# A change to a kernel

A Trainium2 kernel in raw Bass. Each change is traced through the code before it is run; then its result is given, and at the end why.

## The inputs

From the reference program:

~~~python
kernel_name = 'mk_xattn_ffn_d1_seqx_r4_4c352e'
~~~

The reference program's inputs, by name, type and shape:

~~~text
x: float32 [4, 512, 512]
ctx_1024: float32 [4, 512, 256]
L0_xattn_Wq: float32 [128, 256]
L0_xattn_bq: float32 [128]
L0_xattn_Wk: float32 [128, 256]
L0_xattn_bk: float32 [128]
L0_ffn_W_up: float32 [512, 512]
L0_ffn_W_down: float32 [512, 512]
L0_ffn_W_gate: float32 [8, 512]
L0_ffn_W_expert: float32 [512, 512]
~~~

## The kernel

This version passes the check below. Parts that the changes do not touch are left out, as marked.

~~~python
from contextlib import ExitStack
import concourse.bass as bass
from concourse import mybir
ALU = mybir.AluOpType
ACT = mybir.ActivationFunctionType
AX = mybir.AxisListType
F32 = mybir.dt.float32
PART = mybir.dt.float16
P = 128
W_SCALE = 2.0**4
EPS = 1e-5
def build(nc, x, xT, ctxT, WqkbT, WupT, WdownT, Wexpg, out):
    B, _, LT, D = x.shape
    KT = D // P
    L = LT * P
    CT = ctxT.shape[2]
    H = (WqkbT.shape[1] - 2) // (2 * CT)
    E = Wexpg.shape[1] // KT - D
    A_SCALE = float(D)
    assert D == L and H == P and E == 8 and B == 4 and LT == 4 and CT == 2
    es = ExitStack()
    def sb(name, shape, dt=F32):
        return es.enter_context(nc.sbuf_tensor(name, shape, dt))
    def bank(name):
        return es.enter_context(nc.psum_tensor(name, [P, 512], F32))
    def sem(name):
        return es.enter_context(nc.semaphore(name))
    with es:
        x_sb = sb("x_sb", [P, LT, D])
        xT_sb = sb("xT_sb", [P, KT, L])
        xT_hi = sb("xT_hi", [P, KT, L], PART)
        xT_lo = sb("xT_lo", [P, KT, L], PART)
        ctx_sb = [sb(f"ctx_sb{i}", [P, CT, L]) for i in range(2)]
        ctx_hi = [sb(f"ctx_hi{i}", [P, CT, L], PART) for i in range(2)]
        ctx_lo = [sb(f"ctx_lo{i}", [P, CT, L], PART) for i in range(2)]
# ... lines 36 to 43 left out
        yT = sb("yT", [P, 2 * KT, L], PART)
# ... lines 45 to 50 left out
        wqk_hi = sb("wqk_hi", [P, CT, 2, H], PART)
        wqk_lo = sb("wqk_lo", [P, CT, 2, H], PART)
# ... lines 53 to 55 left out
        wexp = wexpg[:, 0:KT * D].rearrange("p (k d) -> p k d", k=KT)
        wgate = wexpg[:, KT * D:KT * (D + E)].rearrange("p (k e) -> p k e", k=KT)
        wexp_hi = sb("wexp_hi", [P, KT, D], PART)
        wexp_lo = sb("wexp_lo", [P, KT, D], PART)
# ... lines 60 to 94 left out
        ctx_in = [sem(f"ctx_in{i}") for i in range(2)]
        xT0b_in = sem("xT0b_in")
        x_in, xT_in = sem("x_in"), sem("xT_in")
        wqk_in = sem("wqk_in")
        wup_in, wexp_in, wdown_in = sem("wup_in"), sem("wexp_in"), sem("wdown_in")
        out_stored = [sem(f"out_stored{t}") for t in range(LT)]
        zeros_ready, constants_ready = sem("zeros_ready"), sem("constants_ready")
        bias_ready = sem("bias_ready")
        wqk_hi_ready, wqk_split = sem("wqk_hi_ready"), sem("wqk_split")
        wgate_scaled, wgate_hi_ready, wgate_split = sem("wgate_scaled"), sem("wgate_hi_ready"), sem("wgate_split")
        wexp_scaled, wexp_hi_ready, wexp_split = sem("wexp_scaled"), sem("wexp_hi_ready"), sem("wexp_split")
        wup_hi_ready, wup_split = sem("wup_hi_ready"), sem("wup_split")
        wdown_scaled, wdown_hi_ready, wdown_split = sem("wdown_scaled"), sem("wdown_hi_ready"), sem("wdown_split")
        ctx0a_hi_ready, ctx0b_hi_ready, ctx1_hi_ready = (
            sem("ctx0a_hi_ready"), sem("ctx0b_hi_ready"), sem("ctx1_hi_ready"))
        ctx_hi_ready, ctx_split = sem("ctx_hi_ready"), sem("ctx_split")
        xT0b_hi_ready = sem("xT0b_hi_ready")
        xT_hi_ready, xT_split = sem("xT_hi_ready"), sem("xT_split")
        proj0_ready, proj_ready = sem("proj0_ready"), sem("proj_ready")
        qk0_hi_ready, qk0_split = sem("qk0_hi_ready"), sem("qk0_split")
        qk_hi_ready, qk_split = sem("qk_hi_ready"), sem("qk_split")
        energy_ready = sem("energy_ready")
        max_ready, neg_max_ready = sem("max_ready"), sem("neg_max_ready")
# ... lines 118 to 125 left out
        mix_ready = sem("mix_ready")
# ... lines 127 to 138 left out
        expert_ready, base_ready = sem("expert_ready"), sem("base_ready")
        up_ready, hT_hi_ready, hT_split = sem("up_ready"), sem("hT_hi_ready"), sem("hT_split")
        down_ready, out_ready = sem("down_ready"), sem("out_ready")
        def proj_bank(b, i):
            return big[i] if b == 0 else big[6 + i] if b == 1 else big[4 + i]
        def energy_bank(b, m):
            return big[m] if b == 0 and m >= 2 else big[4 + m]
        def turned_bank(m):
            return big[4 + m % 2]
        def low(t):
            return big[t]
        def high(t):
            return big[4 + t]
        gate_bank = big[3]
        first_parts = ((1, slice(0, L), proj_bank(0, 1)), (0, slice(0, P), big[3]), (0, slice(P, L), proj_bank(0, 0)))
        TURNED_Y = 2
        def nth_sent(b, t):
            return b * LT + t + 1 - TURNED_Y
        def times_sent(b, t):
            return b + (t >= TURNED_Y)
        halves = (slice(0, KT // 2), slice(KT // 2, KT))
        def down_parts(b, t):
            if b == B - 1 and t == LT - 1:
                return (slice(0, D // 2), high(t)), (slice(D // 2, D // 2 + P), low(0)), (slice(D - P, D), low(1))
            return ((slice(0, D), high(t)),)
        block = es.enter_context(nc.Block())
        @block.sync
        def _(sp):
            def load_ctx(b):
                if b >= 2:
                    sp.wait_ge(ctx_split, (b - 1) * CT)
                sp.dma_start(ctx_sb[b % 2][:], ctxT[b]).then_inc(ctx_in[b % 2], 16)
            def load_x(b):
                if b >= 1:
                    sp.wait_ge(x2_ready, b * LT)
                sp.dma_start(x_sb[:], x[b]).then_inc(x_in, 16)
            def load_xT(b):
                sp.wait_ge(xT_split, b * 2)
                sp.dma_start(xT_sb[:], xT[b]).then_inc(xT_in, 16)
            def turn_attn(b):
                sp.wait_ge(mix_ready, b * LT)
                for m in range(KT):
                    sp.wait_ge(attn_split, (b - 1) * KT + m + 1)
                    sp.dma_start_transpose(attnT[:, :, m * P:(m + 1) * P], attn[:, m, :]).then_inc(attnT_in, 16)
            def turn_y(b):
                if b >= 1:
                    sp.wait_ge(expert_ready, b * LT)
                for t in range(LT) if b >= 1 else range(TURNED_Y, LT):
                    sp.wait_ge(y_split, nth_sent(b, t))
                    sp.dma_start_transpose(yT[:, :, t * P:(t + 1) * P], y_hl[:, t, :]).then_inc(yT_in[t], 16)
            def store(b, tiles):
                for t in tiles:
                    for h, (cols, _) in enumerate(down_parts(b, t)):
                        sp.wait_ge(out_ready, b * LT + t + h + 1)
                        sp.dma_start(out[b, :, t, cols], base[:, t, cols]).then_inc(out_stored[t], 16)
            sp.dma_start(wqkb[:], WqkbT).then_inc(wqk_in, 16)
            load_ctx(1)
            sp.dma_start(xT_sb[:, halves[0], :], xT[0][:, halves[0], :]).then_inc(xT_in, 16)
            sp.dma_start(xT_sb[:, halves[1], :], xT[0][:, halves[1], :]).then_inc(xT0b_in, 16)
            load_x(0)
            sp.dma_start(wexpg[:], Wexpg).then_inc(wexp_in, 16)
            sp.dma_start(wup[:], WupT).then_inc(wup_in, 16)
            load_xT(1)
            sp.dma_start(wdown[:], WdownT).then_inc(wdown_in, 16)
            for b in range(B - 1):
                turn_y(b)
                load_x(b + 1)
                if b + 2 < B:
                    load_ctx(b + 2)
                turn_attn(b + 1)
                if b + 2 < B:
                    load_xT(b + 2)
                store(b, (0, 1, 2, 3) if b < B - 2 else (0, 1))
            turn_y(B - 1)
            store(B - 2, (2, 3))
            store(B - 1, (0, 1, 2, 3))
            for t in range(LT):
                sp.wait_ge(out_stored[t], (B + 2 * (t == LT - 1)) * 16)
        @block.tensor
        def _(pe):
            def product(bank_out, lhs_hi, lhs_lo, rhs_hi, rhs_lo, n):
                for k in range(n):
                    pe.matmul(bank_out, lhs_hi(k), rhs_hi(k), start=(k == 0), stop=False)
                    pe.matmul(bank_out, lhs_hi(k), rhs_lo(k), start=False, stop=False)
                    mm = pe.matmul(bank_out, lhs_lo(k), rhs_hi(k), start=False, stop=(k == n - 1))
                return mm
            def project(b):
                pe.wait_ge(ctx_split, b * CT + CT)
                hi, lo = ctx_hi[b % 2], ctx_lo[b % 2]
                for i in range(2):
                    pe.wait_ge(out_ready, (b - 2) * LT + i + 1)
                    product(proj_bank(b, i)[:], lambda c: wqk_hi[:, c, i, :], lambda c: wqk_lo[:, c, i, :],
                            lambda c: hi[:, c, :], lambda c: lo[:, c, :], CT).then_inc(proj_ready, 1)
            def project_second_high(i):
                pe.wait_ge(ctx1_hi_ready, 1)
                for c in range(CT):
                    pe.matmul(proj_bank(1, i)[:], wqk_hi[:, c, i, :], ctx_hi[1][:, c, :], start=(c == 0), stop=False)
                    pe.matmul(proj_bank(1, i)[:], wqk_lo[:, c, i, :], ctx_hi[1][:, c, :], start=False, stop=False)
            def project_second_low():
                pe.wait_ge(ctx_split, 2 * CT)
                for i in range(2):
                    for c in range(CT):
                        mm = pe.matmul(proj_bank(1, i)[:], wqk_hi[:, c, i, :], ctx_lo[1][:, c, :],
                                       start=False, stop=(c == CT - 1))
                    mm.then_inc(proj_ready, 1)
            def energies(b, tiles):
                pe.wait_ge(qk_split, b * 2)
                for m in tiles:
                    if b == 1:
                        pe.wait_ge(turned_split, KT)
                    else:
                        pe.wait_ge(out_ready, (b - 2) * LT + m + 1)
                    rows = slice(m * P, m * P + P)
                    product(energy_bank(b, m)[:], lambda k: qk_hi[:, 0, rows], lambda k: qk_lo[:, 0, rows],
                            lambda k: qk_hi[:, 1, :], lambda k: qk_lo[:, 1, :], 1).then_inc(energy_ready, 1)
            def project_first():
                def part(n, w, x, c, first=False, last=False):
                    i, cols, to = first_parts[n]
                    return pe.matmul(to[:, cols], w[:, c, i, :], x[:, c, cols], start=first, stop=last)
                hi, lo = ctx_hi[0], ctx_lo[0]
                pe.wait_ge(ctx0a_hi_ready, 1)
                pe.wait_ge(wqk_hi_ready, 1)
                for n in range(3):
                    part(n, wqk_hi, hi, 0, first=True)
                pe.wait_ge(ctx0b_hi_ready, 1)
                part(0, wqk_hi, hi, 1)
                pe.wait_ge(wqk_split, 1)
                for c in range(CT):
                    part(0, wqk_lo, hi, c)
                for n in (1, 2):
                    part(n, wqk_hi, hi, 1)
                pe.wait_ge(ctx_split, 1)
                part(0, wqk_hi, lo, 0)
                for n in (1, 2):
                    part(n, wqk_lo, hi, 0)
                pe.wait_ge(ctx_split, CT)
                part(0, wqk_hi, lo, 1, last=True).then_inc(proj0_ready, 1)
                for n in (1, 2):
                    part(n, wqk_lo, hi, 1)
                    part(n, wqk_hi, lo, 0)
                    part(n, wqk_hi, lo, 1, last=True).then_inc(proj0_ready, 1)
            def energies_first():
                def high_part(m):
                    pe.matmul(energy_bank(0, m)[:], qk_hi[:, 0, m * P:m * P + P], qk_hi[:, 1, :], start=True, stop=False)
                def low_parts(m):
                    rows = slice(m * P, m * P + P)
                    pe.matmul(energy_bank(0, m)[:], qk_hi[:, 0, rows], qk_lo[:, 1, :], start=False, stop=False)
                    pe.matmul(energy_bank(0, m)[:], qk_lo[:, 0, rows], qk_hi[:, 1, :],
                              start=False, stop=True).then_inc(energy_ready, 1)
                pe.wait_ge(qk0_hi_ready, 2)
                high_part(0)
                pe.wait_ge(qk0_split, 2)
                low_parts(0)
                pe.wait_ge(qk0_hi_ready, 3)
                for m in range(1, KT):
                    high_part(m)
                pe.wait_ge(qk0_split, 3)
                for m in range(1, KT):
                    low_parts(m)
            def turn_first(m):
                pe.wait_ge(attn_ready, m + 1)
                if m >= 2:
                    pe.wait_ge(turned_split, m - 1)
                for k in range(KT):
                    mm = pe.transpose(turned_bank(m)[:, k * P:(k + 1) * P], ex[:, m, k * P:(k + 1) * P], identity[:])
                mm.then_inc(turned_ready, 1)
            def turn_y_first(t):
                pe.wait_ge(y_ready, t + 1)
                for k in range(KT):
                    mm = pe.transpose(low(t)[:, k * P:(k + 1) * P], y[:, t, k * P:(k + 1) * P], identity[:])
                mm.then_inc(y_turned, 1)
            def mix_product(t, cols):
                rows = slice(t * P, t * P + P)
                return product(low(t)[:, cols], lambda k: xT_hi[:, k, rows], lambda k: xT_lo[:, k, rows],
                               lambda k: attnT[:, k, cols], lambda k: attnT[:, KT + k, cols], KT)
            def mix_first(tiles):
                pe.wait_ge(turned_split, KT)
                for t in tiles:
                    mix_product(t, slice(2 * P, D)).then_inc(mix_ready, 1)
            def mix(b, tiles):
                pe.wait_ge(attnT_in, b * KT * 16)
                pe.wait_ge(xT_split, b * 2 + 2)
                for t in tiles:
                    pe.wait_ge(base_ready, (b - 1) * LT + t + 1)
                    mix_product(t, slice(0, D)).then_inc(mix_ready, 1)
            def expert(b, tiles):
                if b == 0:
                    pe.wait_ge(wexp_split, KT)
                for t in tiles:
                    if times_sent(b, t):
                        pe.wait_ge(yT_in[t], times_sent(b, t) * 16)
                    else:
                        pe.wait_ge(y_turned_split, t + 1)
                    pe.wait_ge(x2_ready, b * LT + t + 1)
                    if t == LT - 1:
                        pe.wait_ge(logits_ready, b + 1)
                    rows = slice(t * P, t * P + P)
                    product(low(t)[:], lambda k: yT[:, k, rows], lambda k: yT[:, KT + k, rows],
                            lambda k: wexp_hi[:, k, :], lambda k: wexp_lo[:, k, :], KT).then_inc(expert_ready, 1)
            def gates(b, tiles):
                if b == 0:
                    pe.wait_ge(wgate_split, 1)
                pe.wait_ge(x2_ready, b * LT + LT)
                if tiles[-1] == LT - 1:
                    pe.wait_ge(yT_in[LT - 1], times_sent(b, LT - 1) * 16)
                for t in tiles:
                    rows = slice(t * P, t * P + P)
                    g = gate_bank[:, t * 2 * E:(t + 1) * 2 * E]
                    for k in range(KT):
                        pe.matmul(g, yT[:, k, rows], wgate_hl[:, k, :, :].rearrange("p a e -> p (a e)"),
                                  start=(k == 0), stop=False)
                        mm = pe.matmul(g[:, 0:E], yT[:, KT + k, rows], wgate_hl[:, k, 0, :],
                                       start=False, stop=(k == KT - 1))
                if tiles[-1] == LT - 1:
                    mm.then_inc(gate_ready, 1)
            def up(b):
                if b == 0:
                    pe.wait_ge(wup_split, KT)
                for f in range(KT):
                    if b < B - 1:
                        pe.wait_ge(exp_ready, (b + 1) * KT + f + 1)
                    else:
                        pe.wait_ge(out_ready, (b - 1) * LT + f + 1)
                    rows = slice(f * P, f * P + P)
                    product(high(f)[:], lambda k: wup_hi[:, k, rows], lambda k: wup_lo[:, k, rows],
                            lambda k: yT[:, k, :], lambda k: yT[:, KT + k, :], KT).then_inc(up_ready, 1)
            def down(b, tiles):
                if b == 0:
                    pe.wait_ge(wdown_split, KT)
                pe.wait_ge(hT_split, b * KT + KT)
                for t in tiles:
                    rows = slice(t * P, t * P + P)
                    for cols, to in down_parts(b, t):
                        if to is low(0):
                            pe.wait_ge(base_ready, b * LT + 1)
                        elif to is low(1):
                            pe.wait_ge(base_ready, b * LT + 2)
                        product(to[:, cols], lambda k: hT_hi[:, k, rows], lambda k: hT_lo[:, k, rows],
                                lambda k: wdown_hi[:, k, cols], lambda k: wdown_lo[:, k, cols], KT).then_inc(down_ready, 1)
            def keep_warm(bank_out, n):
                for _ in range(n):
                    pe.matmul(bank_out[:], zeros[:, 0:P], zeros[:], start=True, stop=True)
            pe.wait_ge(zeros_ready, 1)
            keep_warm(high(0), 10)
            project_first()
            project_second_high(0)
            energies_first()
            project_second_high(1)
            pe.wait_ge(constants_ready, 2)
            turn_first(0)
            project_second_low()
            pe.wait_ge(xT_hi_ready, 1)
            pe.wait_ge(xT0b_hi_ready, 1)
            pe.wait_ge(turned_hi_ready, 1)
            for t in range(2):
                for k in range(KT):
                    pe.matmul(low(t)[:, 0:P], xT_hi[:, k, t * P:(t + 1) * P], attnT[:, k, 0:P], start=(k == 0), stop=False)
            turn_first(1)
            pe.wait_ge(turned_split, 1)
            for t in range(2):
                for k in range(KT):
                    pe.matmul(low(t)[:, 0:P], xT_hi[:, k, t * P:(t + 1) * P], attnT[:, KT + k, 0:P], start=False, stop=False)
            pe.wait_ge(xT_split, 2)
            for t in range(2):
# ... lines 403 to 447 left out
        def _(act):
            def ctx_high(b):
                act.wait_ge(ctx_in[b % 2], 16 * (b // 2 + 1))
                if b == 2:
                    act.wait_ge(proj0_ready, 3)
                else:
                    act.wait_ge(proj_ready, (b - 2) * 2)
                nc.scalar.copy(ctx_hi[b % 2][:], ctx_sb[b % 2][:]).then_inc(ctx_hi_ready, 1)
            def xT_high(b):
                act.wait_ge(xT_in, b * 16 + 16)
                if b >= 1:
                    act.wait_ge(mix_ready, b * LT)
                for h in halves if b >= 1 else halves[:1]:
                    nc.scalar.copy(xT_hi[:, h, :], xT_sb[:, h, :]).then_inc(xT_hi_ready, 1)
            def qk_high_first():
                for n, (i, cols, at) in enumerate(first_parts):
                    act.wait_ge(proj0_ready, n + 1)
                    nc.scalar.activation(qk_hi[:, i, cols], at[:, cols], ACT.Identity,
                                         bias=bias_scaled[:, i:i + 1]).then_inc(qk0_hi_ready, 1)
            def qk_high(b):
                act.wait_ge(energy_ready, b * KT)
                for i in range(2):
                    act.wait_ge(proj_ready, (b - 1) * 2 + i + 1)
                    nc.scalar.activation(qk_hi[:, i, :], proj_bank(b, i)[:], ACT.Identity,
                                         bias=bias_scaled[:, i:i + 1]).then_inc(qk_hi_ready, 1)
            def exps(b, m):
                act.wait_ge(neg_max_ready, b * KT + m + 1)
                if b == 1:
                    act.wait_ge(turned_ready, m + 1)
                if b >= 2:
                    act.wait_ge(attn_split, (b - 2) * KT + m + 1)
                nc.scalar.activation(ex[:, m, :], energy_bank(b, m)[:], ACT.Exp, bias=neg_max[:, b, m:m + 1],
                                     scale=1 / W_SCALE**2, accum_out=row_sum[:, b, m:m + 1]).then_inc(exp_ready, 1)
            def normalize_first(m):
                act.wait_ge(row_inv_ready, m + 1)
                nc.scalar.mul(ex[:, m, :], ex[:, m, :], row_inv[:, 0, m:m + 1]).then_inc(attn_ready, 1)
            def turned_high(m):
                act.wait_ge(turned_ready, m + 1)
                nc.scalar.mul(attnT[:, 0:KT, m * P:(m + 1) * P], turned_bank(m)[:].rearrange("p (k c) -> p k c", k=KT),
                              A_SCALE).then_inc(turned_hi_ready, 1)
            def attn_high(b, m):
                act.wait_ge(row_scale_ready, b)
                if b >= 2:
                    act.wait_ge(attnT_in, (b - 1) * KT * 16)
                nc.scalar.mul(attn[:, m, 0:D], ex[:, m, :], row_scale[:, b, m:m + 1]).then_inc(attn_hi_ready, 1)
            def centre(b, t):
                n = b * LT + t
                act.wait_ge(var2_ready, 2 * n + 2)
                nc.scalar.activation(x2[:, t, :], x2[:, t, :], ACT.Identity, bias=neg_mean2[:, b, t:t + 1]).then_inc(x2_centred, 1)
                act.wait_ge(x2_centred, n + 1)
                act.wait_ge(rstd2_ready, n + 1)
            def norm_first(t):
                centre(0, t)
                nc.scalar.mul(y[:, t, :], x2[:, t, :], rstd2[:, 0, t:t + 1]).then_inc(y_ready, 1)
            def norm(b, t):
                centre(b, t)
                if b >= 1 and times_sent(b - 1, t):
                    act.wait_ge(yT_in[t], times_sent(b - 1, t) * 16)
                nc.scalar.mul(y_hl[:, t, 0:D], x2[:, t, :], rstd2[:, b, t:t + 1]).then_inc(y_hi_ready, 1)
            def y_turned_high(t):
                act.wait_ge(y_turned, t + 1)
                nc.scalar.copy(yT[:, 0:KT, t * P:(t + 1) * P],
                               low(t)[:].rearrange("p (k c) -> p k c", k=KT)).then_inc(y_turned_hi, 1)
            def shift_x2(b, t):
                act.wait_ge(shift2_ready, b + 1)
                if times_sent(b, t):
                    act.wait_ge(y_split, nth_sent(b, t))
                nc.scalar.activation(x2[:, t, :], x2[:, t, :], ACT.Identity, bias=shift2[:, b, t:t + 1]).then_inc(x2_shifted, 1)
            def gate_exp(b):
                act.wait_ge(top_diff_ready, b + 1)
                nc.scalar.activation(top_exp[:, b, :, :], top_diff[:, b, :, :], ACT.Exp,
                                     scale=1 / W_SCALE).then_inc(top_exp_ready, 1)
            def relu_high(b, f):
                act.wait_ge(up_ready, b * KT + f + 1)
                if b >= 1:
                    act.wait_ge(down_ready, b * LT)
                nc.scalar.activation(hT_hi[:, f, :], high(f)[:], ACT.Relu).then_inc(hT_hi_ready, 1)
            def weight_scale(arrived, w, scaled):
                act.wait_ge(arrived, 16)
                nc.scalar.mul(w, w, W_SCALE).then_inc(scaled, 1)
            def weight_high(arrived, hi, w, ready):
                act.wait_ge(arrived, 16)
                nc.scalar.mul(hi, w, W_SCALE).then_inc(ready, 1)
            def weight_round(scaled, n, hi, w, ready):
                act.wait_ge(scaled, n)
                nc.scalar.copy(hi, w).then_inc(ready, 1)
            nc.scalar.dma_start(ctx_sb[0][:], ctxT[0]).then_inc(ctx_in[0], 16)
            act.wait_ge(wqk_in, 16)
            nc.scalar.mul(wqk_hi[:], wqk, W_SCALE).then_inc(wqk_hi_ready, 1)
            nc.scalar.mul(bias_scaled[:], bias, W_SCALE).then_inc(bias_ready, 1)
            act.wait_ge(ctx_in[0], 16)
            nc.scalar.copy(ctx_hi[0][:, 1, :], ctx_sb[0][:, 1, :]).then_inc(ctx0b_hi_ready, 1)
            act.wait_ge(bias_ready, 1)
            qk_high_first()
            xT_high(0)
            exps(0, 0)
            normalize_first(0)
            exps(0, 1)
            turned_high(0)
            normalize_first(1)
            exps(0, 2)
            turned_high(1)
            exps(0, 3)
# ... lines 551 to 554 left out
            qk_high(1)
            weight_round(wexp_scaled, 1, wexp_hi[:, 0, :], wexp[:, 0, :], wexp_hi_ready)
            weight_round(wexp_scaled, 2, wexp_hi[:, 1, :], wexp[:, 1, :], wexp_hi_ready)
            weight_round(wexp_scaled, KT, wexp_hi[:, halves[1], :], wexp[:, halves[1], :], wexp_hi_ready)
# ... lines 559 to 600 left out
        def _(dve):
            def qk_low_first():
                for n, (i, cols, at) in enumerate(first_parts):
                    dve.wait_ge(qk0_hi_ready, n + 1)
                    nc.vector.scalar_tensor_tensor(out=qk_lo[:, i, cols], in0=at[:, cols],
                                                   scalar=bias_scaled[:, i:i + 1], in1=qk_hi[:, i, cols],
                                                   op0=ALU.add, op1=ALU.subtract).then_inc(qk0_split, 1)
            def qk_low(b):
                for i in range(2):
                    dve.wait_ge(qk_hi_ready, (b - 1) * 2 + i + 1)
                    nc.vector.scalar_tensor_tensor(out=qk_lo[:, i, :], in0=proj_bank(b, i)[:],
                                                   scalar=bias_scaled[:, i:i + 1], in1=qk_hi[:, i, :],
                                                   op0=ALU.add, op1=ALU.subtract).then_inc(qk_split, 1)
            def maxima(b, m):
                dve.wait_ge(energy_ready, b * KT + m + 1)
                nc.vector.tensor_reduce(row_max[:, b, m:m + 1], energy_bank(b, m)[:], AX.X, ALU.max).then_inc(max_ready, 1)
                dve.wait_ge(max_ready, b * KT + m + 1)
                nc.vector.tensor_scalar(neg_max[:, b, m:m + 1], row_max[:, b, m:m + 1], -1 / W_SCALE**2, None,
                                        ALU.mult).then_inc(neg_max_ready, 1)
            def inverse_first(m):
                dve.wait_ge(exp_ready, m + 1)
                nc.vector.reciprocal(row_inv[:, 0, m:m + 1], row_sum[:, 0, m:m + 1]).then_inc(row_inv_ready, 1)
            def inverse_sums(b):
                dve.wait_ge(exp_ready, b * KT + KT)
                nc.vector.reciprocal(row_inv[:, b, :], row_sum[:, b, :]).then_inc(row_inv_ready, 1)
                dve.wait_ge(row_inv_ready, KT + b)
                nc.vector.tensor_scalar(row_scale[:, b, :], row_inv[:, b, :], A_SCALE, None,
                                        ALU.mult).then_inc(row_scale_ready, 1)
            def turned_low(m):
                dve.wait_ge(turned_hi_ready, m + 1)
                cols = slice(m * P, (m + 1) * P)
                nc.vector.scalar_tensor_tensor(out=attnT[:, KT:2 * KT, cols],
                                               in0=turned_bank(m)[:].rearrange("p (k c) -> p k c", k=KT),
                                               scalar=A_SCALE, in1=attnT[:, 0:KT, cols],
                                               op0=ALU.mult, op1=ALU.subtract).then_inc(turned_split, 1)
            def attn_low(b, m):
                dve.wait_ge(attn_hi_ready, (b - 1) * KT + m + 1)
                nc.vector.scalar_tensor_tensor(out=attn[:, m, D:2 * D], in0=ex[:, m, :], scalar=row_scale[:, b, m:m + 1],
                                               in1=attn[:, m, 0:D], op0=ALU.mult, op1=ALU.subtract).then_inc(attn_split, 1)
            def statistics1(b, tiles):
                dve.wait_ge(x_in, b * 16 + 16)
                for t in tiles:
                    nc.vector.bn_stats(stats1[:, b, t, :], x_sb[:, t, :]).then_inc(stats1_ready, 1)
            def variance1(b):
                for t in range(LT):
                    dve.wait_ge(stats1_ready, b * LT + t + 1)
                    nc.vector.bn_aggr(mean_var1[:, b, t, :], stats1[:, b, t, :]).then_inc(mean1_ready, 1)
                dve.wait_ge(mean1_ready, b * LT + LT)
                nc.vector.tensor_scalar(var1[:, b, :], mean_var1[:, b, :, 1], EPS, A_SCALE**2,
                                        ALU.add, ALU.mult).then_inc(var1_ready, 1)
                nc.vector.tensor_scalar(neg_mean1[:, b, :], mean_var1[:, b, :, 0], -A_SCALE, None,
                                        ALU.mult).then_inc(var1_ready, 1)
            def residual(b, t):
                n = b * LT + t + 1
                dve.wait_ge(mix_ready, n)
                if t == 0:
                    dve.wait_ge(rstd1_ready, b + 1)
# ... lines 658 to 670 left out
            def y_low(b, t):
                dve.wait_ge(y_hi_ready, nth_sent(b, t))
                nc.vector.scalar_tensor_tensor(out=y_hl[:, t, D:2 * D], in0=x2[:, t, :], scalar=rstd2[:, b, t:t + 1],
                                               in1=y_hl[:, t, 0:D], op0=ALU.mult, op1=ALU.subtract).then_inc(y_split, 1)
            def y_turned_low(t):
                dve.wait_ge(y_turned_hi, t + 1)
                cols = slice(t * P, (t + 1) * P)
                nc.vector.tensor_tensor(yT[:, KT:2 * KT, cols], low(t)[:].rearrange("p (k c) -> p k c", k=KT),
                                        yT[:, 0:KT, cols], ALU.subtract).then_inc(y_turned_split, 1)
            def weight_low(hi_ready, lo, w, hi, ready):
                dve.wait_ge(hi_ready, 1)
                for k in range(KT):
                    nc.vector.scalar_tensor_tensor(out=lo[:, k, :], in0=w[:, k, :], scalar=W_SCALE, in1=hi[:, k, :],
                                                   op0=ALU.mult, op1=ALU.subtract).then_inc(ready, 1)
            def gate_top(b):
                dve.wait_ge(gate_ready, b + 1)
                nc.vector.tensor_reduce(logits[:, b, :, :], gate_bank[:, 0:LT * 2 * E].rearrange("p (t a e) -> p t e a", t=LT, a=2),
                                        AX.X, ALU.add).then_inc(logits_ready, 1)
                dve.wait_ge(logits_ready, b + 1)
                for t in range(LT):
                    nc.vector.max(top[:, b, t, :], logits[:, b, t, :]).then_inc(top_ready, 1)
                dve.wait_ge(top_ready, b * LT + LT)
                nc.vector.tensor_tensor(top_diff[:, b, :, :], top[:, b, :, 0:2], top[:, b, :, 0:1].to_broadcast([P, LT, 2]),
                                        ALU.subtract).then_inc(top_diff_ready, 1)
            def gate_route(b):
                dve.wait_ge(top_exp_ready, b + 1)
                nc.vector.tensor_reduce(top_sum[:, b, :], top_exp[:, b, :, :], AX.X, ALU.add).then_inc(top_sum_ready, 1)
                dve.wait_ge(top_sum_ready, b + 1)
                nc.vector.reciprocal(top_inv[:, b, :], top_sum[:, b, :]).then_inc(top_inv_ready, 1)
                dve.wait_ge(top_inv_ready, b + 1)
                nc.vector.scalar_tensor_tensor(out=top_prob[:, b, :, :], in0=top_exp[:, b, :, :], scalar=1 / W_SCALE,
                                               in1=top_inv[:, b, :].unsqueeze(2).to_broadcast([P, LT, 2]),
                                               op0=ALU.mult, op1=ALU.mult).then_inc(top_prob_ready, 1)
                dve.wait_ge(top_prob_ready, b + 1)
                nc.vector.tensor_reduce(route[:, b, :], top_prob[:, b, :, :], AX.X, ALU.add).then_inc(route_ready, 1)
            def add_expert(b, t):
                dve.wait_ge(route_ready, b + 1)
                dve.wait_ge(expert_ready, b * LT + t + 1)
                dve.wait_ge(x2_shifted, b * LT + t + 1)
                if b >= 1:
                    dve.wait_ge(out_stored[t], b * 16)
                nc.vector.scalar_tensor_tensor(out=base[:, t, :], in0=low(t)[:], scalar=route[:, b, t:t + 1], in1=x2[:, t, :],
                                               op0=ALU.mult, op1=ALU.add).then_inc(base_ready, 1)
            def relu_low(b, f):
                dve.wait_ge(hT_hi_ready, b * KT + f + 1)
                nc.vector.scalar_tensor_tensor(out=hT_lo[:, f, :], in0=high(f)[:], scalar=0.0, in1=hT_hi[:, f, :],
                                               op0=ALU.max, op1=ALU.subtract).then_inc(hT_split, 1)
            def finish(b, t):
                dve.wait_ge(base_ready, b * LT + t + 1)
                for h, (cols, to) in enumerate(down_parts(b, t)):
                    dve.wait_ge(down_ready, b * LT + t + h + 1)
                    nc.vector.scalar_tensor_tensor(out=base[:, t, cols], in0=to[:, cols], scalar=1 / W_SCALE**2,
                                                   in1=base[:, t, cols], op0=ALU.mult, op1=ALU.add).then_inc(out_ready, 1)
            nc.vector.memset(zeros[:], 0.0).then_inc(zeros_ready, 1)
            dve.wait_ge(ctx_in[0], 16)
            nc.vector.tensor_copy(ctx_hi[0][:, 0, :], ctx_sb[0][:, 0, :]).then_inc(ctx0a_hi_ready, 1)
            dve.wait_ge(wqk_hi_ready, 1)
            nc.vector.scalar_tensor_tensor(out=wqk_lo[:], in0=wqk, scalar=W_SCALE, in1=wqk_hi[:],
                                           op0=ALU.mult, op1=ALU.subtract).then_inc(wqk_split, 1)
            dve.wait_ge(ctx0a_hi_ready, 1)
            nc.vector.tensor_tensor(ctx_lo[0][:, 0, :], ctx_sb[0][:, 0, :], ctx_hi[0][:, 0, :], ALU.subtract).then_inc(ctx_split, 1)
            dve.wait_ge(ctx0b_hi_ready, 1)
            nc.vector.tensor_tensor(ctx_lo[0][:, 1, :], ctx_sb[0][:, 1, :], ctx_hi[0][:, 1, :], ALU.subtract).then_inc(ctx_split, 1)
            dve.wait_ge(ctx_in[1], 16)
            nc.vector.tensor_copy(ctx_hi[1][:], ctx_sb[1][:]).then_inc(ctx1_hi_ready, 1)
            dve.wait_ge(bias_ready, 1)
            qk_low_first()
            maxima(0, 0)
            dve.wait_ge(xT0b_in, 16)
            nc.vector.tensor_copy(xT_hi[:, halves[1], :], xT_sb[:, halves[1], :]).then_inc(xT0b_hi_ready, 1)
            inverse_first(0)
            maxima(0, 1)
            maxima(0, 2)
            inverse_first(1)
            maxima(0, 3)
            turned_low(0)
            statistics1(0, (0,))
            inverse_first(2)
            turned_low(1)
            inverse_first(3)
            statistics1(0, (1, 2, 3))
# ... lines 752 to 761 left out
            for b in range(B):
# ... lines 763 to 805 left out
                if b != B - 2:
                    finish(b, 2)
                    finish(b, 3)
        @block.gpsimd
        def _(pool):
            nc.gpsimd.memset(identity[:], 0.0).then_inc(constants_ready, 1)
            pool.wait_ge(constants_ready, 1)
            nc.gpsimd.affine_select(out=identity[:], in_=identity[:], compare_op=ALU.not_equal, fill=1.0, base=0,
                                    pattern=[[-1, P]], channel_multiplier=1).then_inc(constants_ready, 1)
            nc.gpsimd.memset(minus_half[:], -0.5).then_inc(constants_ready, 1)
            pool.wait_ge(constants_ready, 3)
            def ctx_low(b, tiles):
                if b == 1:
                    pool.wait_ge(ctx1_hi_ready, 1)
                else:
                    pool.wait_ge(ctx_hi_ready, b - 1)
                for c in tiles:
                    nc.gpsimd.tensor_tensor(ctx_lo[b % 2][:, c, :], ctx_sb[b % 2][:, c, :], ctx_hi[b % 2][:, c, :],
                                            ALU.subtract).then_inc(ctx_split, 1)
            def xT_low(b):
                for h, half in enumerate(halves):
                    if b == 0:
                        pool.wait_ge(xT0b_hi_ready, 1)
                        pool.wait_ge(xT_hi_ready, 1)
                    else:
                        pool.wait_ge(xT_hi_ready, b * 2 + h)
                    nc.gpsimd.tensor_tensor(xT_lo[:, half, :], xT_sb[:, half, :], xT_hi[:, half, :],
                                            ALU.subtract).then_inc(xT_split, 1)
            def power1(b):
                pool.wait_ge(var1_ready, b * 2 + 2)
                nc.gpsimd.tensor_tensor(rstd1[:, b, :], var1[:, b, :], minus_half[:], ALU.pow).then_inc(rstd1_ready, 1)
                pool.wait_ge(rstd1_ready, b + 1)
                nc.gpsimd.tensor_tensor(shift1[:, b, :], neg_mean1[:, b, :], rstd1[:, b, :], ALU.mult).then_inc(shift1_ready, 1)
            def power2(b, t):
                n = b * LT + t + 1
                pool.wait_ge(var2_ready, 2 * n - 1)
                nc.gpsimd.tensor_tensor(rstd2[:, b, t:t + 1], var2[:, b, t:t + 1], minus_half[:, 0:1], ALU.pow).then_inc(rstd2_ready, 1)
            def total_shift(b):
                pool.wait_ge(shift1_ready, b + 1)
                pool.wait_ge(var2_ready, 2 * (b * LT + LT))
                nc.gpsimd.tensor_tensor(shift2[:, b, :], shift1[:, b, :], neg_mean2[:, b, :], ALU.subtract).then_inc(shift2_ready, 1)
            def weight_scale(arrived, w, tiles, scaled):
                pool.wait_ge(arrived, 16)
                for k in tiles:
                    nc.gpsimd.tensor_scalar(w[:, k, :], w[:, k, :], W_SCALE, None, ALU.mult).then_inc(scaled, 1)
            def weight_low(hi_ready, n, lo, w, hi, tiles, ready):
                pool.wait_ge(hi_ready, n)
                for k in tiles:
                    nc.gpsimd.tensor_tensor(lo[:, k, :], w[:, k, :], hi[:, k, :], ALU.subtract).then_inc(ready, 1)
            ctx_low(1, range(CT))
            xT_low(0)
            weight_scale(wexp_in, wexp, range(KT), wexp_scaled)
            power1(0)
            weight_low(wexp_hi_ready, 2, wexp_lo, wexp, wexp_hi, (0, 1), wexp_split)
            power2(0, 0)
            weight_low(wexp_hi_ready, 3, wexp_lo, wexp, wexp_hi, (2,), wexp_split)
            power2(0, 1)
            weight_low(wexp_hi_ready, 3, wexp_lo, wexp, wexp_hi, (3,), wexp_split)
            power2(0, 2)
            pool.wait_ge(wgate_hi_ready, 1)
            nc.gpsimd.tensor_tensor(wgate_hl[:, :, 1, :], wgate, wgate_hl[:, :, 0, :], ALU.subtract).then_inc(wgate_split, 1)
            power2(0, 3)
            total_shift(0)
            weight_scale(wdown_in, wdown, range(KT), wdown_scaled)
            weight_low(wdown_hi_ready, 1, wdown_lo, wdown, wdown_hi, range(KT), wdown_split)
            for b in range(1, B):
                xT_low(b)
                power1(b)
                if b + 1 < B:
                    ctx_low(b + 1, range(CT))
                for t in range(LT):
                    power2(b, t)
                total_shift(b)
def kernel(**inputs):
    import numpy as np
    import concourse.bacc as bacc
    from concourse.bass_utils import run_bass_kernel_spmd
    def tiled(a, rows, cols):
        return np.ascontiguousarray(a.reshape(rows, P, cols).transpose(1, 0, 2))
    x = np.asarray(inputs["x"])
    ctx = np.asarray(inputs["ctx_1024"])
    B, L, D = x.shape
    C = ctx.shape[2]
# ... lines 889 to 893 left out
        "ctxT": np.stack([tiled(ctx[b].T, C // P, L) for b in range(B)]),
# ... lines 895 to 904 left out
    args = [nc.dram_tensor(f"in_{name}", a.shape, mybir.dt.from_np(a.dtype), kind="ExternalInput").ap()
            for name, a in arrays.items()]
    args.append(nc.dram_tensor("out", (B, P, L // P, D), F32, kind="ExternalOutput").ap())
# ... lines 908 to 912 left out
~~~

## The check

Each version is built for the chip and then run in the instruction-level simulator with its race detector on. The run must end, and the outputs must be finite and agree with the reference within bounds. A version can fail by a data race, a semaphore race, a deadlock, NaN or inf, wrong values, a read of memory that it has not written, or a refusal by the build. The simulator fills memory that was never written with NaN and refuses most reads of bytes that still belong to an earlier tile.

## Change 1, to the kernel above

~~~diff
--- before.py
+++ after.py
@@ -105,10 +105,9 @@
         wexp_scaled, wexp_hi_ready, wexp_split = sem("wexp_scaled"), sem("wexp_hi_ready"), sem("wexp_split")
         wup_hi_ready, wup_split = sem("wup_hi_ready"), sem("wup_split")
         wdown_scaled, wdown_hi_ready, wdown_split = sem("wdown_scaled"), sem("wdown_hi_ready"), sem("wdown_split")
-        ctx0a_hi_ready, ctx0b_hi_ready, ctx1_hi_ready = (
-            sem("ctx0a_hi_ready"), sem("ctx0b_hi_ready"), sem("ctx1_hi_ready"))
-        ctx_hi_ready, ctx_split = sem("ctx_hi_ready"), sem("ctx_split")
-        xT0b_hi_ready = sem("xT0b_hi_ready")
+        ctx0a_hi_ready, ctx0b_hi_ready = sem("ctx0a_hi_ready"), sem("ctx0b_hi_ready")
+        ctx1a_hi_ready, ctx1b_hi_ready = sem("ctx1a_hi_ready"), sem("ctx1b_hi_ready")
+        ctx_hi_ready, ctx0_split, ctx_split = sem("ctx_hi_ready"), sem("ctx0_split"), sem("ctx_split")
         xT_hi_ready, xT_split = sem("xT_hi_ready"), sem("xT_split")
         proj0_ready, proj_ready = sem("proj0_ready"), sem("proj_ready")
         qk0_hi_ready, qk0_split = sem("qk0_hi_ready"), sem("qk0_split")
@@ -165,8 +164,10 @@
         @block.sync
         def _(sp):
             def load_ctx(b):
-                if b >= 2:
-                    sp.wait_ge(ctx_split, (b - 1) * CT)
+                if b == 2:
+                    sp.wait_ge(ctx0_split, CT)
+                elif b == 3:
+                    sp.wait_ge(ctx_split, CT)
                 sp.dma_start(ctx_sb[b % 2][:], ctxT[b]).then_inc(ctx_in[b % 2], 16)
             def load_x(b):
                 if b >= 1:
@@ -192,6 +193,7 @@
                         sp.wait_ge(out_ready, b * LT + t + h + 1)
                         sp.dma_start(out[b, :, t, cols], base[:, t, cols]).then_inc(out_stored[t], 16)
             sp.dma_start(wqkb[:], WqkbT).then_inc(wqk_in, 16)
+            load_ctx(0)
             load_ctx(1)
             sp.dma_start(xT_sb[:, halves[0], :], xT[0][:, halves[0], :]).then_inc(xT_in, 16)
             sp.dma_start(xT_sb[:, halves[1], :], xT[0][:, halves[1], :]).then_inc(xT0b_in, 16)
@@ -223,19 +225,20 @@
                     mm = pe.matmul(bank_out, lhs_lo(k), rhs_hi(k), start=False, stop=(k == n - 1))
                 return mm
             def project(b):
-                pe.wait_ge(ctx_split, b * CT + CT)
+                pe.wait_ge(ctx_split, b * CT)
                 hi, lo = ctx_hi[b % 2], ctx_lo[b % 2]
                 for i in range(2):
                     pe.wait_ge(out_ready, (b - 2) * LT + i + 1)
                     product(proj_bank(b, i)[:], lambda c: wqk_hi[:, c, i, :], lambda c: wqk_lo[:, c, i, :],
                             lambda c: hi[:, c, :], lambda c: lo[:, c, :], CT).then_inc(proj_ready, 1)
-            def project_second_high(i):
-                pe.wait_ge(ctx1_hi_ready, 1)
+            def project_second_high():
                 for c in range(CT):
-                    pe.matmul(proj_bank(1, i)[:], wqk_hi[:, c, i, :], ctx_hi[1][:, c, :], start=(c == 0), stop=False)
-                    pe.matmul(proj_bank(1, i)[:], wqk_lo[:, c, i, :], ctx_hi[1][:, c, :], start=False, stop=False)
+                    pe.wait_ge((ctx1a_hi_ready, ctx1b_hi_ready)[c], 1)
+                    for i in range(2):
+                        pe.matmul(proj_bank(1, i)[:], wqk_hi[:, c, i, :], ctx_hi[1][:, c, :], start=(c == 0), stop=False)
+                        pe.matmul(proj_bank(1, i)[:], wqk_lo[:, c, i, :], ctx_hi[1][:, c, :], start=False, stop=False)
             def project_second_low():
-                pe.wait_ge(ctx_split, 2 * CT)
+                pe.wait_ge(ctx_split, CT)
                 for i in range(2):
                     for c in range(CT):
                         mm = pe.matmul(proj_bank(1, i)[:], wqk_hi[:, c, i, :], ctx_lo[1][:, c, :],
@@ -258,22 +261,21 @@
                 hi, lo = ctx_hi[0], ctx_lo[0]
                 pe.wait_ge(ctx0a_hi_ready, 1)
                 pe.wait_ge(wqk_hi_ready, 1)
-                for n in range(3):
-                    part(n, wqk_hi, hi, 0, first=True)
+                part(0, wqk_hi, hi, 0, first=True)
+                pe.wait_ge(wqk_split, 1)
+                part(0, wqk_lo, hi, 0)
                 pe.wait_ge(ctx0b_hi_ready, 1)
                 part(0, wqk_hi, hi, 1)
-                pe.wait_ge(wqk_split, 1)
-                for c in range(CT):
-                    part(0, wqk_lo, hi, c)
+                part(0, wqk_lo, hi, 1)
                 for n in (1, 2):
-                    part(n, wqk_hi, hi, 1)
-                pe.wait_ge(ctx_split, 1)
+                    part(n, wqk_hi, hi, 0, first=True)
+                pe.wait_ge(ctx0_split, 1)
                 part(0, wqk_hi, lo, 0)
+                pe.wait_ge(ctx0_split, CT)
+                part(0, wqk_hi, lo, 1, last=True).then_inc(proj0_ready, 1)
                 for n in (1, 2):
                     part(n, wqk_lo, hi, 0)
-                pe.wait_ge(ctx_split, CT)
-                part(0, wqk_hi, lo, 1, last=True).then_inc(proj0_ready, 1)
-                for n in (1, 2):
+                    part(n, wqk_hi, hi, 1)
                     part(n, wqk_lo, hi, 1)
                     part(n, wqk_hi, lo, 0)
                     part(n, wqk_hi, lo, 1, last=True).then_inc(proj0_ready, 1)
@@ -322,8 +324,6 @@
                     pe.wait_ge(base_ready, (b - 1) * LT + t + 1)
                     mix_product(t, slice(0, D)).then_inc(mix_ready, 1)
             def expert(b, tiles):
-                if b == 0:
-                    pe.wait_ge(wexp_split, KT)
                 for t in tiles:
                     if times_sent(b, t):
                         pe.wait_ge(yT_in[t], times_sent(b, t) * 16)
@@ -333,6 +333,14 @@
                     if t == LT - 1:
                         pe.wait_ge(logits_ready, b + 1)
                     rows = slice(t * P, t * P + P)
+                    if b == 0 and t == 0:
+                        for k in range(KT):
+                            pe.matmul(low(t)[:], yT[:, KT + k, rows], wexp_hi[:, k, :], start=(k == 0), stop=False)
+                            pe.matmul(low(t)[:], yT[:, k, rows], wexp_hi[:, k, :], start=False, stop=False)
+                            pe.wait_ge(wexp_split, k + 1)
+                            mm = pe.matmul(low(t)[:], yT[:, k, rows], wexp_lo[:, k, :], start=False, stop=(k == KT - 1))
+                        mm.then_inc(expert_ready, 1)
+                        continue
                     product(low(t)[:], lambda k: yT[:, k, rows], lambda k: yT[:, KT + k, rows],
                             lambda k: wexp_hi[:, k, :], lambda k: wexp_lo[:, k, :], KT).then_inc(expert_ready, 1)
             def gates(b, tiles):
@@ -381,14 +389,12 @@
             pe.wait_ge(zeros_ready, 1)
             keep_warm(high(0), 10)
             project_first()
-            project_second_high(0)
             energies_first()
-            project_second_high(1)
+            project_second_high()
             pe.wait_ge(constants_ready, 2)
             turn_first(0)
             project_second_low()
-            pe.wait_ge(xT_hi_ready, 1)
-            pe.wait_ge(xT0b_hi_ready, 1)
+            pe.wait_ge(xT_hi_ready, 2)
             pe.wait_ge(turned_hi_ready, 1)
             for t in range(2):
                 for k in range(KT):
@@ -455,10 +461,12 @@
                 nc.scalar.copy(ctx_hi[b % 2][:], ctx_sb[b % 2][:]).then_inc(ctx_hi_ready, 1)
             def xT_high(b):
                 act.wait_ge(xT_in, b * 16 + 16)
-                if b >= 1:
-                    act.wait_ge(mix_ready, b * LT)
-                for h in halves if b >= 1 else halves[:1]:
+                act.wait_ge(mix_ready, b * LT)
+                for h in halves:
                     nc.scalar.copy(xT_hi[:, h, :], xT_sb[:, h, :]).then_inc(xT_hi_ready, 1)
+            def xT_first_high(n):
+                act.wait_ge((xT_in, xT0b_in)[n], 16)
+                nc.scalar.copy(xT_hi[:, halves[n], :], xT_sb[:, halves[n], :]).then_inc(xT_hi_ready, 1)
             def qk_high_first():
                 for n, (i, cols, at) in enumerate(first_parts):
                     act.wait_ge(proj0_ready, n + 1)
@@ -531,7 +539,6 @@
             def weight_round(scaled, n, hi, w, ready):
                 act.wait_ge(scaled, n)
                 nc.scalar.copy(hi, w).then_inc(ready, 1)
-            nc.scalar.dma_start(ctx_sb[0][:], ctxT[0]).then_inc(ctx_in[0], 16)
             act.wait_ge(wqk_in, 16)
             nc.scalar.mul(wqk_hi[:], wqk, W_SCALE).then_inc(wqk_hi_ready, 1)
             nc.scalar.mul(bias_scaled[:], bias, W_SCALE).then_inc(bias_ready, 1)
@@ -539,8 +546,11 @@
             nc.scalar.copy(ctx_hi[0][:, 1, :], ctx_sb[0][:, 1, :]).then_inc(ctx0b_hi_ready, 1)
             act.wait_ge(bias_ready, 1)
             qk_high_first()
-            xT_high(0)
+            act.wait_ge(ctx_in[1], 16)
+            nc.scalar.copy(ctx_hi[1][:, 1, :], ctx_sb[1][:, 1, :]).then_inc(ctx1b_hi_ready, 1)
+            xT_first_high(0)
             exps(0, 0)
+            xT_first_high(1)
             normalize_first(0)
             exps(0, 1)
             turned_high(0)
@@ -722,27 +732,23 @@
                     nc.vector.scalar_tensor_tensor(out=base[:, t, cols], in0=to[:, cols], scalar=1 / W_SCALE**2,
                                                    in1=base[:, t, cols], op0=ALU.mult, op1=ALU.add).then_inc(out_ready, 1)
             nc.vector.memset(zeros[:], 0.0).then_inc(zeros_ready, 1)
-            dve.wait_ge(ctx_in[0], 16)
-            nc.vector.tensor_copy(ctx_hi[0][:, 0, :], ctx_sb[0][:, 0, :]).then_inc(ctx0a_hi_ready, 1)
             dve.wait_ge(wqk_hi_ready, 1)
             nc.vector.scalar_tensor_tensor(out=wqk_lo[:], in0=wqk, scalar=W_SCALE, in1=wqk_hi[:],
                                            op0=ALU.mult, op1=ALU.subtract).then_inc(wqk_split, 1)
+            dve.wait_ge(ctx_in[0], 16)
+            nc.vector.tensor_copy(ctx_hi[0][:, 0, :], ctx_sb[0][:, 0, :]).then_inc(ctx0a_hi_ready, 1)
             dve.wait_ge(ctx0a_hi_ready, 1)
-            nc.vector.tensor_tensor(ctx_lo[0][:, 0, :], ctx_sb[0][:, 0, :], ctx_hi[0][:, 0, :], ALU.subtract).then_inc(ctx_split, 1)
+            nc.vector.tensor_tensor(ctx_lo[0][:, 0, :], ctx_sb[0][:, 0, :], ctx_hi[0][:, 0, :], ALU.subtract).then_inc(ctx0_split, 1)
             dve.wait_ge(ctx0b_hi_ready, 1)
-            nc.vector.tensor_tensor(ctx_lo[0][:, 1, :], ctx_sb[0][:, 1, :], ctx_hi[0][:, 1, :], ALU.subtract).then_inc(ctx_split, 1)
-            dve.wait_ge(ctx_in[1], 16)
-            nc.vector.tensor_copy(ctx_hi[1][:], ctx_sb[1][:]).then_inc(ctx1_hi_ready, 1)
+            nc.vector.tensor_tensor(ctx_lo[0][:, 1, :], ctx_sb[0][:, 1, :], ctx_hi[0][:, 1, :], ALU.subtract).then_inc(ctx0_split, 1)
             dve.wait_ge(bias_ready, 1)
             qk_low_first()
             maxima(0, 0)
-            dve.wait_ge(xT0b_in, 16)
-            nc.vector.tensor_copy(xT_hi[:, halves[1], :], xT_sb[:, halves[1], :]).then_inc(xT0b_hi_ready, 1)
+            maxima(0, 1)
             inverse_first(0)
-            maxima(0, 1)
             maxima(0, 2)
+            maxima(0, 3)
             inverse_first(1)
-            maxima(0, 3)
             turned_low(0)
             statistics1(0, (0,))
             inverse_first(2)
@@ -815,20 +821,16 @@
             nc.gpsimd.memset(minus_half[:], -0.5).then_inc(constants_ready, 1)
             pool.wait_ge(constants_ready, 3)
             def ctx_low(b, tiles):
-                if b == 1:
-                    pool.wait_ge(ctx1_hi_ready, 1)
-                else:
+                if b >= 2:
                     pool.wait_ge(ctx_hi_ready, b - 1)
                 for c in tiles:
+                    if b == 1:
+                        pool.wait_ge((ctx1a_hi_ready, ctx1b_hi_ready)[c], 1)
                     nc.gpsimd.tensor_tensor(ctx_lo[b % 2][:, c, :], ctx_sb[b % 2][:, c, :], ctx_hi[b % 2][:, c, :],
                                             ALU.subtract).then_inc(ctx_split, 1)
             def xT_low(b):
                 for h, half in enumerate(halves):
-                    if b == 0:
-                        pool.wait_ge(xT0b_hi_ready, 1)
-                        pool.wait_ge(xT_hi_ready, 1)
-                    else:
-                        pool.wait_ge(xT_hi_ready, b * 2 + h)
+                    pool.wait_ge(xT_hi_ready, b * 2 + h + 1)
                     nc.gpsimd.tensor_tensor(xT_lo[:, half, :], xT_sb[:, half, :], xT_hi[:, half, :],
                                             ALU.subtract).then_inc(xT_split, 1)
             def power1(b):
@@ -852,16 +854,20 @@
                 pool.wait_ge(hi_ready, n)
                 for k in tiles:
                     nc.gpsimd.tensor_tensor(lo[:, k, :], w[:, k, :], hi[:, k, :], ALU.subtract).then_inc(ready, 1)
+            pool.wait_ge(ctx_in[1], 16)
+            nc.gpsimd.tensor_copy(ctx_hi[1][:, 0, :], ctx_sb[1][:, 0, :]).then_inc(ctx1a_hi_ready, 1)
             ctx_low(1, range(CT))
             xT_low(0)
-            weight_scale(wexp_in, wexp, range(KT), wexp_scaled)
+            weight_scale(wexp_in, wexp, (0, 1, 2), wexp_scaled)
             power1(0)
-            weight_low(wexp_hi_ready, 2, wexp_lo, wexp, wexp_hi, (0, 1), wexp_split)
+            weight_scale(wexp_in, wexp, (3,), wexp_scaled)
+            weight_low(wexp_hi_ready, 1, wexp_lo, wexp, wexp_hi, (0,), wexp_split)
             power2(0, 0)
+            weight_low(wexp_hi_ready, 2, wexp_lo, wexp, wexp_hi, (1,), wexp_split)
+            power2(0, 1)
             weight_low(wexp_hi_ready, 3, wexp_lo, wexp, wexp_hi, (2,), wexp_split)
-            power2(0, 1)
+            power2(0, 2)
             weight_low(wexp_hi_ready, 3, wexp_lo, wexp, wexp_hi, (3,), wexp_split)
-            power2(0, 2)
             pool.wait_ge(wgate_hi_ready, 1)
             nc.gpsimd.tensor_tensor(wgate_hl[:, :, 1, :], wgate, wgate_hl[:, :, 0, :], ALU.subtract).then_inc(wgate_split, 1)
             power2(0, 3)
~~~

### Trace

1. The hunks in order:
 - Semaphores: `ctx1_hi_ready` and `xT0b_hi_ready` go; `ctx1a_hi_ready`, `ctx1b_hi_ready` and `ctx0_split` come.
 - SP `load_ctx`: waits for b = 2, 3; `load_ctx(0)` moves from ACT to SP.
 - PE `project`, `project_second_high`, `project_second_low`: new `ctx_split` counts, with c as the outer loop.
 - PE `project_first`: matmuls reordered in banks 0, 1, 3.
 - PE `expert`: the `wexp_split` wait moves inside tile 0 of batch 0.
 - PE main: the second projection follows the energies; one wait `xT_hi_ready >= 2`.
 - ACT: `xT_high` simplified, `xT_first_high` new, ctx_hi[1] chunk 1 copied here.
 - DVE: start order changed, ctx_hi[1] and xT_hi copies removed, `maxima` earlier.
 - Pool: ctx_hi[1] chunk 0 copy, `ctx_low`/`xT_low` waits, wexp order.

2. Does `load_ctx(2)` overwrite ctx_sb[0] too early? It waits `ctx0_split >= 2`. The second increment is DVE's subtraction of chunk 1, after `ctx0b_hi_ready`, so ACT's copy is done. DVE's chunk 0 copy is waited on through `ctx0a_hi_ready`. Both `ctx_in[0] >= 16` waits lie before that point, so the increment to 32 cannot meet them.

3. `load_ctx(3)` waits `ctx_split >= 2`. Only Pool increments `ctx_split` now: 2 from b = 1, 4 from b = 2, 6 from b = 3. Pool's first two subtractions wait on `ctx1a_hi_ready` (its own copy) and `ctx1b_hi_ready` (ACT's copy). All reads of ctx_sb[1] and both `ctx_in[1]` waits are therefore past.

4. `project(2)` waits 4 and `project(3)` waits 6, which match. ACT's `ctx_high(2)` overwrites ctx_hi[0] after `proj0_ready >= 3`; PE had waited `ctx0_split >= 2`, so DVE's readers are done. `ctx_high(3)` waits `proj_ready >= 2`, which follows PE's `ctx_split >= 2`, so Pool's read of ctx_hi[1] is done. Pool's overwrites of ctx_lo follow `ctx_hi_ready` and inherit these orders.

5. `project_first` terms. Part 0: hi·hi 0 (start), lo·hi 0, hi·hi 1, lo·hi 1, hi·lo 0, hi·lo 1 (stop). Parts 1 and 2: hi·hi 0 (start), lo·hi 0, hi·hi 1, lo·hi 1, hi·lo 0, hi·lo 1. Each has six products. Every operand is waited for: `wqk_split` before the first lo·hi, `ctx0b_hi_ready` before chunk 1, `ctx0_split` 1 and 2 before hi·lo. The groups are in separate banks 1, 3, 0, so no start clears another's bits.

6. `project_second_high` writes banks 6 and 7, with start at c = 0 once per bank. Chunk 0 waits on 1a and chunk 1 on 1b. The energies use banks 4, 5, 2, 3. `high_part(3)` overwrites bank 3 after `qk0_split >= 2` and `qk0_hi_ready >= 3`, so part 1's readers are done. The wait for 3 splits still covers bank 0 before the mixing matmuls.

7. Do the start sequences lock? ACT finishes `qk_high_first`, copies chunk 1 from a load with no wait, rounds half 0, then `exps(0,0)` needs DVE's `maxima(0,0)`. DVE's `maxima(0,1)` needs `energy_ready >= 2`, which PE gives after `qk0_split >= 3`, posted earlier on DVE. `inverse_first(0)` needs `exp_ready >= 1`. `maxima` 2 and 3 need only the energies. `inverse_first(1)` needs `exps(0,1)`, which ACT reaches after `normalize_first(0)` and `row_inv_ready >= 1`. `turned_low(0)` needs `turn_first(0)`; PE gets there once ctx1a and ctx1b are posted. ACT's `normalize_first(1)` needs `row_inv_ready >= 2`, posted before `turned_low(0)`. No cycle.

8. xT: ACT posts `xT_hi_ready` 1 and 2 for the halves of batch 0, then 2b+1 and 2b+2. Pool waits `b * 2 + h + 1`: 1, 2, then 3, 4, and last 7, 8. PE waits 2 before reading all four chunks. `load_xT(1)` waits `xT_split >= 2`, after both copies and subtractions. `xT_high(1)` waits `mix_ready >= 4`, and PE had waited `xT_split >= 2`, so Pool's reads are over. `xT_high(0)` is no longer called in the printed lines.

9. `expert(0, t=0)` reads `wexp_hi[:, k, :]` before `pe.wait_ge(wexp_split, k + 1)`. Is wexp_hi written by then? PE first waits `y_turned_split >= 1`, since `times_sent(0, 0)` is false. DVE posts it after `y_turned_hi >= 1`, posted by ACT's `y_turned_high(0)`. ACT's three `weight_round` calls cover chunks 0, 1 and 2–3. The four hidden lines before `qk_high(1)` still owe the turns of rows 2 and 3, so the y turn comes after the rounds. The Trainium skill's PSUM page calls ScalarE's queue strict FIFO and says engine-attached updates fire on completion. The later increment thus stands behind the rounds, for every k. The read looked bare but is ordered.

10. wexp_lo[k] is written by Pool in the order 0, 1, 2, 3, so `wexp_split >= k + 1` is exact. Tiles t >= 1 follow tile 0 on PE, which ended with the wait for 4. The sum has lo·hi (start at k = 0), hi·hi, hi·lo, with stop at k = 3: twelve products, as before. The first call for batch 0 must start at tile 0; that call is left out.

11. Pool's wexp order: scale 0, 1, 2, `power1(0)`, scale 3, low 0 (`wexp_hi_ready >= 1`), `power2(0,0)`, low 1 (2), `power2(0,1)`, low 2 (3), `power2(0,2)`, low 3 (3). Counts match the three rounds: chunk 0, chunk 1, chunks 2 and 3. ACT's three rounds wait `wexp_scaled` >= 1, 2 and 4, so each low part reads scaled data already signalled complete.

12. New dependency: ACT's third round now waits behind `power1(0)`, hence on DVE's `variance1(0)` and x. The turns and `qk_high(1)` precede the rounds on ACT, so DVE work on those cannot block it. Only a DVE wait on a later ACT result before `variance1(0)` would lock; those lines are left out. The x load has no wait for b = 0.

13. Another: low 3 now follows `power2(0,2)`, so the end of `expert(0,0)` waits on `var2_ready >= 5`, thus on mixing of tile 2. PE would lock only if tile 0's expert preceded tile 2's mixing, or if DVE needed a later PE turn before the statistics of tile 2. The PE and DVE lines for this are left out. All mixing before the experts is the natural order, since PE has begun the mix and the experts need normalized y.

14. DVE start: wqk_lo waits `wqk_hi_ready`, and `ctx_in[0]` is waited before the copy. Pool's new `tensor_copy` is SBUF fp32 to SBUF fp16, legal for that engine. Semaphores grow by one.

15. Weighing: the printed lines give no missing order, no lock and full sums. The riskiest new access is PE's read of wexp_hi before `wexp_split`, closed by `pe.wait_ge(y_turned_split, t + 1)` and ACT's order. The remaining doubt is a cycle through the left-out lines of steps 12 and 13. The forecast is a pass.

Verdict before the run: it passes the check (chance of passing: 83 in 100).

### Result

The version passed the check. It also gave the right result on a Trainium2 chip.

## Why change 1 passed

A near version failed with a semaphore race:

~~~text
SemaphoreRace: Pool (I-2470) increments semaphore 134:ctx_split from 2 to 3 and is not ordered after PE (I-199)'s wait for it >= 1, which can be met by DVE (I-1827) (incremented it to 1) and also by this update: on hardware the wait may pass after either.
~~~

From that version to this one:

~~~diff
--- before.py
+++ after.py
@@ -108,5 +108,5 @@
         ctx0a_hi_ready, ctx0b_hi_ready = sem("ctx0a_hi_ready"), sem("ctx0b_hi_ready")
         ctx1a_hi_ready, ctx1b_hi_ready = sem("ctx1a_hi_ready"), sem("ctx1b_hi_ready")
-        ctx_hi_ready, ctx_split = sem("ctx_hi_ready"), sem("ctx_split")
+        ctx_hi_ready, ctx0_split, ctx_split = sem("ctx_hi_ready"), sem("ctx0_split"), sem("ctx_split")
         xT_hi_ready, xT_split = sem("xT_hi_ready"), sem("xT_split")
         proj0_ready, proj_ready = sem("proj0_ready"), sem("proj_ready")
@@ -165,6 +165,8 @@
         def _(sp):
             def load_ctx(b):
-                if b >= 2:
-                    sp.wait_ge(ctx_split, (b - 1) * CT)
+                if b == 2:
+                    sp.wait_ge(ctx0_split, CT)
+                elif b == 3:
+                    sp.wait_ge(ctx_split, CT)
                 sp.dma_start(ctx_sb[b % 2][:], ctxT[b]).then_inc(ctx_in[b % 2], 16)
             def load_x(b):
@@ -224,5 +226,5 @@
                 return mm
             def project(b):
-                pe.wait_ge(ctx_split, b * CT + CT)
+                pe.wait_ge(ctx_split, b * CT)
                 hi, lo = ctx_hi[b % 2], ctx_lo[b % 2]
                 for i in range(2):
@@ -237,5 +239,5 @@
                         pe.matmul(proj_bank(1, i)[:], wqk_lo[:, c, i, :], ctx_hi[1][:, c, :], start=False, stop=False)
             def project_second_low():
-                pe.wait_ge(ctx_split, 2 * CT)
+                pe.wait_ge(ctx_split, CT)
                 for i in range(2):
                     for c in range(CT):
@@ -268,7 +270,7 @@
                 for n in (1, 2):
                     part(n, wqk_hi, hi, 0, first=True)
-                pe.wait_ge(ctx_split, 1)
+                pe.wait_ge(ctx0_split, 1)
                 part(0, wqk_hi, lo, 0)
-                pe.wait_ge(ctx_split, CT)
+                pe.wait_ge(ctx0_split, CT)
                 part(0, wqk_hi, lo, 1, last=True).then_inc(proj0_ready, 1)
                 for n in (1, 2):
@@ -737,7 +739,7 @@
             nc.vector.tensor_copy(ctx_hi[0][:, 0, :], ctx_sb[0][:, 0, :]).then_inc(ctx0a_hi_ready, 1)
             dve.wait_ge(ctx0a_hi_ready, 1)
-            nc.vector.tensor_tensor(ctx_lo[0][:, 0, :], ctx_sb[0][:, 0, :], ctx_hi[0][:, 0, :], ALU.subtract).then_inc(ctx_split, 1)
+            nc.vector.tensor_tensor(ctx_lo[0][:, 0, :], ctx_sb[0][:, 0, :], ctx_hi[0][:, 0, :], ALU.subtract).then_inc(ctx0_split, 1)
             dve.wait_ge(ctx0b_hi_ready, 1)
-            nc.vector.tensor_tensor(ctx_lo[0][:, 1, :], ctx_sb[0][:, 1, :], ctx_hi[0][:, 1, :], ALU.subtract).then_inc(ctx_split, 1)
+            nc.vector.tensor_tensor(ctx_lo[0][:, 1, :], ctx_sb[0][:, 1, :], ctx_hi[0][:, 1, :], ALU.subtract).then_inc(ctx0_split, 1)
             dve.wait_ge(bias_ready, 1)
             qk_low_first()
~~~

The easiest place to break was the low-part count of batches 0 and 1.

Before the change, DVE posted both batch 0 increments of `ctx_split`. It then made the `ctx_hi[1]` copy that posted `ctx1_hi_ready`, for which Pool's `ctx_low(1, ...)` waited. So Pool's increments always came third and fourth.

The change gives that copy to Pool (`ctx1a_hi_ready`) and ACT (`ctx1b_hi_ready`). Pool's first subtraction then needs only `ctx_in[1]` and its own copy, so nothing places it after DVE's subtractions.

The near version kept one semaphore. Its message names Pool's update "from 2 to 3" as unordered with PE's wait `>= 1`, which DVE or Pool could meet. PE could then read `ctx_lo[0]` before DVE wrote it. SP's `load_ctx(2)` waits for 2 on the same count, but only after `load_x(1)` has waited `x2_ready >= 4`, which follows the mixing and so PE's wait for 4.

Here DVE alone increments `ctx0_split`, which PE awaits at 1 and `CT` and SP at `CT`. Pool alone increments `ctx_split`, awaited at 2, 4 and 6. Each threshold therefore has one possible source.

The deciding rule comes from the message: an increment that a wait did not count but that could also help to meet it must be ordered after that wait or after the increments that the wait counted.

The trace in hindsight. Steps 2 and 3 decide it: DVE's subtractions post `ctx0_split`, and "Only Pool increments `ctx_split` now". The trace used this for counts and buffer reuse, without saying that the lost `ctx1_hi_ready` order made a shared count unsafe; it named `wexp_hi` as the riskiest access instead. Recounted: Pool reaches 2, 4, 6; `xT_hi_ready` waits end at 7 and 8; low 3 sits behind `var2_ready >= 5`; semaphores net plus one. Step 9 guessed at the four hidden lines before `qk_high(1)` when placing the y turn after the rounds. Steps 12 and 13 left possible cycles open through hidden lines, and step 10 left open the first `expert` call. The pass settles the cycle doubts for this version.

To carry over. When a copy moves to another engine and its semaphore is replaced, check whether that semaphore also ordered two engines' increments of one shared count; if it did, each increment that a wait does not count but that could also help to meet it must again be ordered after that wait or after the increments that the wait counts; a single possible source for each waited threshold is one way to get this.
